# Vector work regrouped per tile into dots, shifts and mixes, first and last passes peeled from the loops, and the last tile's load, mix and store cut into pieces

A Trainium2 kernel in raw Bass, reviewed for correctness before it was run.

## The reference

~~~python
import numpy as np
import jax
import jax.numpy as jnp
def _softmax(x, axis=-1):
    return jax.nn.softmax(x, axis=axis)
def _gelu(x):
    return jax.nn.gelu(x, approximate=True)
def _silu(x):
    return jax.nn.silu(x)
def _sigmoid(x):
    return jax.nn.sigmoid(x)
def _layernorm(x, axis=-1, eps=1e-5):
    m = jnp.mean(x, axis=axis, keepdims=True)
    v = jnp.var(x, axis=axis, keepdims=True)
    return (x - m) / jnp.sqrt(v + eps)
def _scatter_add(tgt, idx, src, axis=0):
    return tgt.at[idx].add(src)
def _segment_sum(src, seg, n):
    return jax.ops.segment_sum(src, seg, n)
kernel_name = 'mk_rec_standalone_d1_rec_27464e'
def setup_inputs(seed: int = 0):
    np.random.seed(seed)
    _w = jnp.asarray
    def _rec_inputs():
        import jax
        import jax.numpy as jnp
        _rk = jax.random.key(seed)
        r_initial = -0.000125008 + 0.999885 * jax.random.normal(jax.random.fold_in(_rk, 1), (16384, 2048), jnp.float32)
        r_X = -1.52775e-05 + 0.999936 * jax.random.normal(jax.random.fold_in(_rk, 2), (16384, 2048), jnp.float32)
        return r_initial, r_X
    r_initial, r_X = _rec_inputs()
    def _L0_rec_setup():
        import jax, jax.numpy as jnp
        import numpy as np
        B, D = (16384, 2048)
        key = jax.random.key(seed)
        k1, k2, k3 = jax.random.split(key, 3)
        stdv = 1.0 / np.sqrt(D)
        initial = jax.random.normal(k1, (B, D), dtype=jnp.float32)
        X = jax.random.normal(k2, (B, D), dtype=jnp.float32)
        alphas = jax.random.uniform(k3, (D, 1), dtype=jnp.float32, minval=-stdv, maxval=stdv)
        bias = jnp.zeros((D,), dtype=jnp.float32)
        return {'initial': initial, 'X': X, 'alphas': alphas, 'bias': bias}
    _L0_rec_all = _L0_rec_setup()
    _L0_rec_in = {k: v for k, v in _L0_rec_all.items() if k in ('alphas', 'bias', )}
    del _L0_rec_all
    return {
        "r_initial": r_initial,
        "r_X": r_X,
        "L0_rec_alphas": _L0_rec_in["alphas"],
        "L0_rec_bias": _L0_rec_in["bias"],
    }
def reference(r_initial, r_X, L0_rec_alphas, L0_rec_bias):
    import jax
    import jax.numpy as jnp
    def _L0_rec_ref(initial, X, alphas, bias):
        import jax, jax.numpy as jnp
        import numpy as np
        B, D = (16384, 2048)
        scale = X @ alphas
        return initial * scale + X + bias
    y = _L0_rec_ref(r_initial, r_X, L0_rec_alphas, L0_rec_bias)
    return y
_drawn_inputs = setup_inputs
def setup_inputs(seed=0):
    import zlib
    import numpy as np
    out = dict(_drawn_inputs(seed))
    spreads = {'L0_rec_bias': (0.0, 0.1)}
    factors = {}
    for name, (base, spread) in spreads.items():
        noise = np.random.default_rng([zlib.crc32(name.encode()), seed]).standard_normal(out[name].shape)
        drawn = base * np.exp(spread * noise) if base else spread * noise
        out[name] = jnp.asarray(drawn.astype(out[name].dtype))
    for name, factor in factors.items():
        out[name] = (out[name] * factor).astype(out[name].dtype)
    return out
~~~

## The kernel before

This version passed the check below.

~~~python
from contextlib import ExitStack
import concourse.bass as bass
from concourse import mybir
from concourse.alu_op_type import AluOpType as ALU
F32 = mybir.dt.float32
PARTITIONS = 128
ROWS = 2
SLOTS = 4
BANK = 512
DMA_DONE = 16
def rec_scale_program(nc, initial, X, alphas, bias, out):
    B, D = X.shape
    TILE_ROWS = PARTITIONS * ROWS
    TILES = B // TILE_ROWS
    BANKS = D // BANK
    assert B % TILE_ROWS == 0 and D % BANK == 0 and TILES % SLOTS == 0 and 2 * BANKS <= 8
    PASSES = TILES // SLOTS
    with ExitStack() as ctx:
        def sbuf(name, shape):
            return ctx.enter_context(nc.sbuf_tensor(name, shape, F32))
        def sem(name):
            return ctx.enter_context(nc.semaphore(name))
        x_tiles = sbuf("x_tiles", [PARTITIONS, SLOTS, ROWS, D])
        init_tiles = sbuf("init_tiles", [PARTITIONS, SLOTS, ROWS, D])
        products = sbuf("products", [PARTITIONS, D])
        scales = sbuf("scales", [PARTITIONS, SLOTS, ROWS])
        ones = sbuf("ones", [1, PARTITIONS])
        alphas_row = sbuf("alphas_row", [1, D])
        bias_row = sbuf("bias_row", [1, D])
        alphas_all = ctx.enter_context(nc.psum_tensor("alphas_all", [PARTITIONS, D], F32))
        bias_all = ctx.enter_context(nc.psum_tensor("bias_all", [PARTITIONS, D], F32))
        alphas_loaded, bias_loaded = sem("alphas_loaded"), sem("bias_loaded")
        ones_ready = sem("ones_ready")
        alphas_spread, bias_spread = sem("alphas_spread"), sem("bias_spread")
        x_loaded = [sem(f"x_loaded{s}") for s in range(SLOTS)]
        init_loaded = [sem(f"init_loaded{s}") for s in range(SLOTS)]
        stored = [sem(f"stored{s}") for s in range(SLOTS)]
        dots_done = sem("dots_done")
        shifts_done = sem("shifts_done")
        mixes_done = sem("mixes_done")
        def x_dram(row0):
            return X[bass.ds(row0, TILE_ROWS), :].rearrange("(p r) d -> p r d", p=PARTITIONS)
        def init_dram(row0):
            return initial[bass.ds(row0, TILE_ROWS), :].rearrange("(p r) d -> p r d", p=PARTITIONS)
        def out_dram(row0):
            return out[bass.ds(row0, TILE_ROWS), :].rearrange("(p r) d -> p r d", p=PARTITIONS)
        block = ctx.enter_context(nc.Block())
        @block.sync
        def _(sp):
            sp.dma_start(alphas_row[:], alphas.rearrange("d a -> a d")).then_inc(alphas_loaded, DMA_DONE)
            sp.dma_start(bias_row[:], bias.rearrange("(a d) -> a d", a=1)).then_inc(bias_loaded, DMA_DONE)
            for s in range(SLOTS):
                sp.dma_start(x_tiles[:, s], x_dram(s * TILE_ROWS)).then_inc(x_loaded[s], DMA_DONE)
                sp.dma_start(init_tiles[:, s], init_dram(s * TILE_ROWS)).then_inc(init_loaded[s], DMA_DONE)
            with sp.Fori(1, PASSES) as n:
                for s in range(SLOTS):
                    row0 = n * (SLOTS * TILE_ROWS) + s * TILE_ROWS
                    sp.wait_ge(mixes_done, n * (SLOTS * ROWS) + (s + 1 - SLOTS) * ROWS)
                    sp.dma_start(x_tiles[:, s], x_dram(row0)).then_inc(x_loaded[s], DMA_DONE)
                    sp.wait_ge(stored[s], n * DMA_DONE)
                    sp.dma_start(init_tiles[:, s], init_dram(row0)).then_inc(init_loaded[s], DMA_DONE)
        @block.tensor
        def _(pe):
            pe.wait_ge(ones_ready, 1)
            pe.wait_ge(alphas_loaded, DMA_DONE)
            for b in range(BANKS):
                cols = slice(b * BANK, (b + 1) * BANK)
                nc.tensor.matmul(alphas_all[:, cols], ones[:], alphas_row[:, cols],
                                 start=True, stop=True).then_inc(alphas_spread, 1)
            pe.wait_ge(bias_loaded, DMA_DONE)
            for b in range(BANKS):
                cols = slice(b * BANK, (b + 1) * BANK)
                nc.tensor.matmul(bias_all[:, cols], ones[:], bias_row[:, cols],
                                 start=True, stop=True).then_inc(bias_spread, 1)
        @block.vector
        def _(dve):
            nc.vector.memset(ones[:], 1.0).then_inc(ones_ready, 1)
            dve.wait_ge(alphas_spread, BANKS)
            dve.wait_ge(bias_spread, BANKS)
            with dve.Fori(0, PASSES) as n:
                for s in range(SLOTS):
                    dve.wait_ge(x_loaded[s], n * DMA_DONE + DMA_DONE)
                    for r in range(ROWS):
                        done = n * (SLOTS * ROWS) + (s * ROWS + r)
                        nc.vector.tensor_tensor_reduce(
                            out=products[:], in0=x_tiles[:, s, r], in1=alphas_all[:], scale=1.0,
                            scalar=0.0, op0=ALU.mult, op1=ALU.add,
                            accum_out=scales[:, s, r:r + 1]).then_inc(dots_done, 1)
                        nc.vector.tensor_tensor(x_tiles[:, s, r], x_tiles[:, s, r], bias_all[:],
                                                ALU.add).then_inc(shifts_done, 1)
                        if r == 0:
                            dve.wait_ge(init_loaded[s], n * DMA_DONE + DMA_DONE)
                        dve.wait_ge(dots_done, done + 1)
                        dve.wait_ge(shifts_done, done + 1)
                        nc.vector.scalar_tensor_tensor(
                            out=init_tiles[:, s, r], in0=init_tiles[:, s, r],
                            scalar=scales[:, s, r:r + 1], in1=x_tiles[:, s, r],
                            op0=ALU.mult, op1=ALU.add).then_inc(mixes_done, 1)
        @block.scalar
        def _(act):
            with act.Fori(0, PASSES) as n:
                for s in range(SLOTS):
                    act.wait_ge(mixes_done, n * (SLOTS * ROWS) + (s + 1) * ROWS)
                    act.dma_start(out_dram(n * (SLOTS * TILE_ROWS) + s * TILE_ROWS),
                                  init_tiles[:, s]).then_inc(stored[s], DMA_DONE)
            for s in range(SLOTS):
                act.wait_ge(stored[s], PASSES * DMA_DONE)
_INS = ['r_initial', 'r_X', 'L0_rec_alphas', 'L0_rec_bias']
_OUTS = [((16384, 2048), 'float32')]
def kernel(**inputs):
    import numpy as _np
    import concourse.bacc as _bacc
    from concourse import mybir as _mybir
    from concourse.bass_utils import run_bass_kernel_spmd as _run
    nc = _bacc.Bacc("TRN2", target_bir_lowering=False, num_devices=1)
    arrays, args = {}, []
    for name in _INS:
        a = _np.ascontiguousarray(inputs[name])
        arrays[f"in_{name}_dram"] = a
        args.append(nc.dram_tensor(f"in_{name}_dram", a.shape, _mybir.dt.from_np(a.dtype), kind="ExternalInput").ap())
    for i, (shape, dtype) in enumerate(_OUTS):
        dt = _mybir.dt.from_np(_np.dtype(dtype))
        args.append(nc.dram_tensor(f"out_{i}_dram", shape, dt, kind="ExternalOutput").ap())
    rec_scale_program(nc, *args)
    r = _run(nc, [arrays], core_ids=[0])
    got = tuple(r.results[0][f"out_{i}_dram"] for i in range(len(_OUTS)))
    return got[0]
~~~

## The change

The kernel computes `initial * (X @ alphas) + X + bias` over 64 tiles of 256 rows in four rotating slots. This version lets the first dot products start as soon as alphas is spread over PSUM, without waiting for bias. It groups each tile's two dots, two shifts and two mixes so that waits on the Vector engine's own results fall behind other work. The last tile's `initial` load, mix and store are split into four pieces, so that the final store overlaps the remaining load and compute.

~~~diff
--- before.py
+++ after.py
@@ -6,24 +6,26 @@
 PARTITIONS = 128
 ROWS = 2
 SLOTS = 4
 BANK = 512
+PIECES = 2
 DMA_DONE = 16
 def rec_scale_program(nc, initial, X, alphas, bias, out):
     B, D = X.shape
     TILE_ROWS = PARTITIONS * ROWS
     TILES = B // TILE_ROWS
     BANKS = D // BANK
-    assert B % TILE_ROWS == 0 and D % BANK == 0 and TILES % SLOTS == 0 and 2 * BANKS <= 8
+    assert B % TILE_ROWS == 0 and D % BANK == 0 and D % PIECES == 0 and TILES % SLOTS == 0
+    assert 2 * BANKS <= 8
     PASSES = TILES // SLOTS
     with ExitStack() as ctx:
         def sbuf(name, shape):
             return ctx.enter_context(nc.sbuf_tensor(name, shape, F32))
         def sem(name):
             return ctx.enter_context(nc.semaphore(name))
         x_tiles = sbuf("x_tiles", [PARTITIONS, SLOTS, ROWS, D])
         init_tiles = sbuf("init_tiles", [PARTITIONS, SLOTS, ROWS, D])
-        products = sbuf("products", [PARTITIONS, D])
+        products = sbuf("products", [PARTITIONS, ROWS, D])
         scales = sbuf("scales", [PARTITIONS, SLOTS, ROWS])
         ones = sbuf("ones", [1, PARTITIONS])
         alphas_row = sbuf("alphas_row", [1, D])
         bias_row = sbuf("bias_row", [1, D])
@@ -33,33 +35,49 @@
         ones_ready = sem("ones_ready")
         alphas_spread, bias_spread = sem("alphas_spread"), sem("bias_spread")
         x_loaded = [sem(f"x_loaded{s}") for s in range(SLOTS)]
         init_loaded = [sem(f"init_loaded{s}") for s in range(SLOTS)]
+        last_init_loaded = [sem(f"last_init_loaded{i}") for i in range(ROWS * PIECES)]
+        last_stored = sem("last_stored")
+        last_mixes_done = sem("last_mixes_done")
         stored = [sem(f"stored{s}") for s in range(SLOTS)]
         dots_done = sem("dots_done")
         shifts_done = sem("shifts_done")
         mixes_done = sem("mixes_done")
-        def x_dram(row0):
-            return X[bass.ds(row0, TILE_ROWS), :].rearrange("(p r) d -> p r d", p=PARTITIONS)
-        def init_dram(row0):
-            return initial[bass.ds(row0, TILE_ROWS), :].rearrange("(p r) d -> p r d", p=PARTITIONS)
-        def out_dram(row0):
-            return out[bass.ds(row0, TILE_ROWS), :].rearrange("(p r) d -> p r d", p=PARTITIONS)
+        def tile_of(dram, row0):
+            return dram[bass.ds(row0, TILE_ROWS), :].rearrange("(p r) d -> p r d", p=PARTITIONS)
+        LAST = SLOTS - 1
+        LAST_ROW0 = (TILES - 1) * TILE_ROWS
+        PIECE = D // PIECES
+        def piece(c):
+            return slice(c * PIECE, (c + 1) * PIECE)
         block = ctx.enter_context(nc.Block())
         @block.sync
         def _(sp):
+            def load_again(n, s):
+                row0 = n * (SLOTS * TILE_ROWS) + s * TILE_ROWS
+                sp.wait_ge(mixes_done, n * (SLOTS * ROWS) + (s + 1 - SLOTS) * ROWS)
+                sp.dma_start(x_tiles[:, s], tile_of(X, row0)).then_inc(x_loaded[s], DMA_DONE)
+                sp.wait_ge(stored[s], n * DMA_DONE)
+                sp.dma_start(init_tiles[:, s], tile_of(initial, row0)).then_inc(init_loaded[s], DMA_DONE)
             sp.dma_start(alphas_row[:], alphas.rearrange("d a -> a d")).then_inc(alphas_loaded, DMA_DONE)
             sp.dma_start(bias_row[:], bias.rearrange("(a d) -> a d", a=1)).then_inc(bias_loaded, DMA_DONE)
             for s in range(SLOTS):
-                sp.dma_start(x_tiles[:, s], x_dram(s * TILE_ROWS)).then_inc(x_loaded[s], DMA_DONE)
-                sp.dma_start(init_tiles[:, s], init_dram(s * TILE_ROWS)).then_inc(init_loaded[s], DMA_DONE)
-            with sp.Fori(1, PASSES) as n:
+                sp.dma_start(x_tiles[:, s], tile_of(X, s * TILE_ROWS)).then_inc(x_loaded[s], DMA_DONE)
+                sp.dma_start(init_tiles[:, s], tile_of(initial, s * TILE_ROWS)).then_inc(init_loaded[s], DMA_DONE)
+            with sp.Fori(1, PASSES - 1) as n:
                 for s in range(SLOTS):
-                    row0 = n * (SLOTS * TILE_ROWS) + s * TILE_ROWS
-                    sp.wait_ge(mixes_done, n * (SLOTS * ROWS) + (s + 1 - SLOTS) * ROWS)
-                    sp.dma_start(x_tiles[:, s], x_dram(row0)).then_inc(x_loaded[s], DMA_DONE)
-                    sp.wait_ge(stored[s], n * DMA_DONE)
-                    sp.dma_start(init_tiles[:, s], init_dram(row0)).then_inc(init_loaded[s], DMA_DONE)
+                    load_again(n, s)
+            for s in range(SLOTS - 1):
+                load_again(PASSES - 1, s)
+            sp.wait_ge(mixes_done, (TILES - SLOTS) * ROWS)
+            sp.dma_start(x_tiles[:, LAST], tile_of(X, LAST_ROW0)).then_inc(x_loaded[LAST], DMA_DONE)
+            sp.wait_ge(stored[LAST], (PASSES - 1) * DMA_DONE)
+            for r in range(ROWS):
+                for c in range(PIECES):
+                    sp.dma_start(init_tiles[:, LAST, r, piece(c)],
+                                 tile_of(initial, LAST_ROW0)[:, r, piece(c)]).then_inc(
+                                     last_init_loaded[r * PIECES + c], DMA_DONE)
         @block.tensor
         def _(pe):
             pe.wait_ge(ones_ready, 1)
             pe.wait_ge(alphas_loaded, DMA_DONE)
@@ -73,39 +91,79 @@
                 nc.tensor.matmul(bias_all[:, cols], ones[:], bias_row[:, cols],
                                  start=True, stop=True).then_inc(bias_spread, 1)
         @block.vector
         def _(dve):
+            def dots(n, s):
+                dve.wait_ge(x_loaded[s], n * DMA_DONE + DMA_DONE)
+                for r in range(ROWS):
+                    nc.vector.tensor_tensor_reduce(
+                        out=products[:, r], in0=x_tiles[:, s, r], in1=alphas_all[:], scale=1.0,
+                        scalar=0.0, op0=ALU.mult, op1=ALU.add,
+                        accum_out=scales[:, s, r:r + 1]).then_inc(dots_done, 1)
+            def shifts(s):
+                for r in range(ROWS):
+                    nc.vector.tensor_tensor(x_tiles[:, s, r], x_tiles[:, s, r], bias_all[:],
+                                            ALU.add).then_inc(shifts_done, 1)
+            def mixes(n, s):
+                dve.wait_ge(init_loaded[s], n * DMA_DONE + DMA_DONE)
+                for r in range(ROWS):
+                    slices = n * (SLOTS * ROWS) + (s * ROWS + r + 1)
+                    dve.wait_ge(dots_done, slices)
+                    dve.wait_ge(shifts_done, slices)
+                    nc.vector.scalar_tensor_tensor(
+                        out=init_tiles[:, s, r], in0=init_tiles[:, s, r],
+                        scalar=scales[:, s, r:r + 1], in1=x_tiles[:, s, r],
+                        op0=ALU.mult, op1=ALU.add).then_inc(mixes_done, 1)
+            def mix_last():
+                dve.wait_ge(dots_done, TILES * ROWS)
+                dve.wait_ge(shifts_done, TILES * ROWS)
+                for r in range(ROWS):
+                    for c in range(PIECES):
+                        dve.wait_ge(last_init_loaded[r * PIECES + c], DMA_DONE)
+                        nc.vector.scalar_tensor_tensor(
+                            out=init_tiles[:, LAST, r, piece(c)], in0=init_tiles[:, LAST, r, piece(c)],
+                            scalar=scales[:, LAST, r:r + 1], in1=x_tiles[:, LAST, r, piece(c)],
+                            op0=ALU.mult, op1=ALU.add).then_inc(last_mixes_done, 1)
             nc.vector.memset(ones[:], 1.0).then_inc(ones_ready, 1)
             dve.wait_ge(alphas_spread, BANKS)
+            dots(0, 0)
             dve.wait_ge(bias_spread, BANKS)
-            with dve.Fori(0, PASSES) as n:
+            shifts(0)
+            mixes(0, 0)
+            for s in range(1, SLOTS):
+                dots(0, s)
+                shifts(s)
+                mixes(0, s)
+            with dve.Fori(1, PASSES - 1) as n:
                 for s in range(SLOTS):
-                    dve.wait_ge(x_loaded[s], n * DMA_DONE + DMA_DONE)
-                    for r in range(ROWS):
-                        done = n * (SLOTS * ROWS) + (s * ROWS + r)
-                        nc.vector.tensor_tensor_reduce(
-                            out=products[:], in0=x_tiles[:, s, r], in1=alphas_all[:], scale=1.0,
-                            scalar=0.0, op0=ALU.mult, op1=ALU.add,
-                            accum_out=scales[:, s, r:r + 1]).then_inc(dots_done, 1)
-                        nc.vector.tensor_tensor(x_tiles[:, s, r], x_tiles[:, s, r], bias_all[:],
-                                                ALU.add).then_inc(shifts_done, 1)
-                        if r == 0:
-                            dve.wait_ge(init_loaded[s], n * DMA_DONE + DMA_DONE)
-                        dve.wait_ge(dots_done, done + 1)
-                        dve.wait_ge(shifts_done, done + 1)
-                        nc.vector.scalar_tensor_tensor(
-                            out=init_tiles[:, s, r], in0=init_tiles[:, s, r],
-                            scalar=scales[:, s, r:r + 1], in1=x_tiles[:, s, r],
-                            op0=ALU.mult, op1=ALU.add).then_inc(mixes_done, 1)
+                    dots(n, s)
+                    shifts(s)
+                    mixes(n, s)
+            for s in range(SLOTS):
+                dots(PASSES - 1, s)
+                shifts(s)
+                if s < LAST:
+                    mixes(PASSES - 1, s)
+            mix_last()
         @block.scalar
         def _(act):
-            with act.Fori(0, PASSES) as n:
+            def store(n, s):
+                act.wait_ge(mixes_done, n * (SLOTS * ROWS) + (s + 1) * ROWS)
+                act.dma_start(tile_of(out, n * (SLOTS * TILE_ROWS) + s * TILE_ROWS),
+                              init_tiles[:, s]).then_inc(stored[s], DMA_DONE)
+            with act.Fori(0, PASSES - 1) as n:
                 for s in range(SLOTS):
-                    act.wait_ge(mixes_done, n * (SLOTS * ROWS) + (s + 1) * ROWS)
-                    act.dma_start(out_dram(n * (SLOTS * TILE_ROWS) + s * TILE_ROWS),
-                                  init_tiles[:, s]).then_inc(stored[s], DMA_DONE)
+                    store(n, s)
+            for s in range(SLOTS - 1):
+                store(PASSES - 1, s)
+            for r in range(ROWS):
+                for c in range(PIECES):
+                    act.wait_ge(last_mixes_done, r * PIECES + c + 1)
+                    act.dma_start(tile_of(out, LAST_ROW0)[:, r, piece(c)],
+                                  init_tiles[:, LAST, r, piece(c)]).then_inc(last_stored, DMA_DONE)
             for s in range(SLOTS):
-                act.wait_ge(stored[s], PASSES * DMA_DONE)
+                act.wait_ge(stored[s], (PASSES if s < LAST else PASSES - 1) * DMA_DONE)
+            act.wait_ge(last_stored, ROWS * PIECES * DMA_DONE)
 _INS = ['r_initial', 'r_X', 'L0_rec_alphas', 'L0_rec_bias']
 _OUTS = [((16384, 2048), 'float32')]
 def kernel(**inputs):
     import numpy as _np
~~~

## The check

The check is the build for the chip, then a run in the instruction-level simulator with its race detector on. The run must end, and the outputs must be finite and agree with the reference within bounds. The ways it can end:

A. it passes
B. a data race: two accesses to the same memory (SBUF, PSUM or DRAM) that nothing orders, a PSUM bank conflict among them
C. a semaphore race: a wait that different increments can meet, or an increment or clear that is not ordered with a wait and can change what the wait sees
D. deadlock or hang: instructions wait on each other for ever, whether the build finds the cycle, the simulator stops, or the run times out
E. NaN or inf turns up in an output or on the way
F. wrong values: finite, but they differ from the reference by more than the check allows
G. a read of memory that was never written or still holds another tile's data, or an access out of bounds
H. the build refuses the kernel: no space, an operand or instruction that the hardware rules do not allow, or a check of the builder such as low-precision accumulation
I. the chip stops the program with an error

## The review, before the run

Constants: TILES = 64, PASSES = 16, SLOTS = 4, ROWS = 2, BANKS = 4, LAST = 3, PIECE = 1024.

**Products and scales.** Both dots of a tile are now issued with no wait between them, so one `products` row buffer would be written twice unordered. `products[:, r]` gives each its own row. The next tile's dots come after `mixes(n, s)`, which waits `dots_done` up to `n*8 + s*2 + 2`, so both earlier writes are complete. This holds across the peel boundaries. After the last tile's dots, nothing writes `products` again. Each mix reads `scales` after its own `dots_done` wait, so the same-engine read after write is covered by a semaphore, as the Trainium skill's "VectorE: DVE Perf Modes" page requires.

**x_tiles.** `shifts` overwrites what `dots` read, with only engine order between them. The earlier passing version did the same with adjacent instructions. A mix reads the shifted row after `wait_ge(shifts_done, slices)`. A reload waits `mixes_done >= 8n + 2s - 6`, exactly the count after tile (n-1, s). The tail wait is `(TILES - SLOTS) * ROWS` = 120, which is tile 59, slot 3 of pass 14.

**init_tiles.** A reload waits `stored[s] >= 16n`. For the last tile, `stored[LAST]` must reach 240; the store loop runs passes 0 to 14 and gives 15 × 16 = 240. The four piece loads have one semaphore each, and `mix_last` waits on each before touching that piece. Pieces are disjoint column ranges, so stores, mixes and loads of different pieces may overlap.

**Counts.**
- `x_loaded[s]`: 16 loads, 256; `dots(15, s)` waits 256.
- `init_loaded[s]`: 256 for s < 3 and 240 for slot 3; `mixes(14, 3)` waits 240, and `mixes(15, 3)` is never called.
- `mixes_done`: 63 tiles × 2 = 126; the largest store wait is 15·8 + 6 = 126.
- `dots_done` and `shifts_done`: 128; `mix_last` waits `TILES * ROWS` = 128.
- `last_mixes_done`: 1 to 4 in (r, c) order on both engines.
- Final waits: `stored` is 256 for three slots and 240 for LAST; `last_stored` is 64.

`Fori(1, PASSES - 1)` covers 1 to 14, with the same exclusive end that the old loops relied on. No engine waits for a count that is never reached, and no cycle appears.

**Semaphore ambiguity.** `dots_done` can now be ahead of the waited value, but one in-order engine makes all the increments. The lagging waits on `mixes_done` already had this form. `last_stored` is shared by four DMAs in flight. The Trainium skill's "DMA: Bandwidth & Descriptors" page warns that a partial count on a shared semaphore does not identify one transfer. Here the only wait is for 4 × 16 = 64, which all four must complete to reach.

**PSUM.** `dots(0, 0)` may run while TensorE writes bias. Each tensor is 8 KiB per partition, so alphas and bias occupy four whole banks each and never share one. `wait_ge(bias_spread, BANKS)` precedes the first shift.

**Space and shapes.** SBUF use is 64 + 64 + 16 + 8 + 8 KiB plus about 0.5 KiB, roughly 161 KiB per partition against about 208 usable. There are 26 semaphores. Piece operands are `[128, 1024]` on both sides, and both SBUF inputs start at partition 0. `LAST_ROW0` is 16128, and 256 rows from there end at 16384.

**Numerics.** Each output element goes through the same fp32 operations; only the last mix is cut along columns.

**Least trusted place.** The four last-tile stores deserve the least trust. They are in flight together, their DRAM ranges interleave by row and column, and they share `last_stored`. Compared element by element the ranges are disjoint, and the full-count wait closes the semaphore question.

Chances: A 90%, B 4%, C 2%, D 1%, E 0.5%, F 0.5%, G 0.5%, H 1%, I 0.5%.

Forecast: A

## The result

The version passed the check.

## An earlier try

An earlier version of this change failed with a data race:

~~~text
RaceCondition: Single-core race (core 0)
WRITE(products) without proper synchronization with prior op WRITE(products) which is DVE instruction #2, but this WRITE is only synchronized with DVE instructions through #1.
Prior Instruction I-156 : DVE TENSOR_TENSOR_REDUCE wait:S[x_loaded0]>=16 out=[dt.float32@products_set:[[2048, 128], [1, 2048]], dt.float32@scales_set:[[8, 128], [1, 1]]] in=[dt.float32@x_tiles_set:[[16384, 128], [1, 2048]], dt.float32@alphas_all_set:[[2048, 128], [1, 2048]], 0, 1] isa_opcode=174 verify=True op_name=TENSOR_TENSOR_REDUCE rd1_en=True subdim=0 shape=CustomDveShape.TTSS imm2=0.0 row=1 perf_max=0 stateful=False 
Current Instruction I-157 : DVE TENSOR_TENSOR_REDUCE out=[dt.float32@products_set:[[2048, 128], [1, 2048]], dt.float32@scales_set+1:[[8, 128], [1, 1]]] in=[dt.float32@x_tiles_set+2048:[[16384, 128], [1, 2048]], dt.float32@alphas_all_set:[[2048, 128], [1, 2048]], 0, 1] isa_opcode=174 verify=True op_name=TENSOR_TENSOR_REDUCE rd1_en=True subdim=0 shape=CustomDveShape.TTSS imm2=0.0 row=1 perf_max=0 stateful=False 
~~~

From that version to this one:

~~~diff
--- before.py
+++ after.py
@@ -24,7 +24,7 @@
             return ctx.enter_context(nc.semaphore(name))
         x_tiles = sbuf("x_tiles", [PARTITIONS, SLOTS, ROWS, D])
         init_tiles = sbuf("init_tiles", [PARTITIONS, SLOTS, ROWS, D])
-        products = sbuf("products", [PARTITIONS, D])
+        products = sbuf("products", [PARTITIONS, ROWS, D])
         scales = sbuf("scales", [PARTITIONS, SLOTS, ROWS])
         ones = sbuf("ones", [1, PARTITIONS])
         alphas_row = sbuf("alphas_row", [1, D])
@@ -96,7 +96,7 @@
                 dve.wait_ge(x_loaded[s], n * DMA_DONE + DMA_DONE)
                 for r in range(ROWS):
                     nc.vector.tensor_tensor_reduce(
-                        out=products[:], in0=x_tiles[:, s, r], in1=alphas_all[:], scale=1.0,
+                        out=products[:, r], in0=x_tiles[:, s, r], in1=alphas_all[:], scale=1.0,
                         scalar=0.0, op0=ALU.mult, op1=ALU.add,
                         accum_out=scales[:, s, r:r + 1]).then_inc(dots_done, 1)
             def shifts(s):
~~~

## Why

**The two dots of a tile.** This is the place the runs decide. An earlier version differed only in the two lines of the last diff: `products` was `[PARTITIONS, D]`, and both dots wrote `out=products[:]`. It stopped with `WRITE(products) without proper synchronization with prior op WRITE(products)`.

The two instructions can be counted out. I-156 waits `S[x_loaded0]>=16`. With `n * DMA_DONE + DMA_DONE`, that value means n = 0 on slot 0, and the wait stands before the first dot, so r = 0. I-157 writes `scales_set+1` and reads `x_tiles_set+2048`, so it is r = 1 of the same tile. The memset is Vector instruction #1 and the first dot is #2. The second dot is known to follow only #1, because `wait_ge(alphas_spread, BANKS)` depends on `ones_ready`. Nothing between the dots waits for #2.

The kernel before the change also had a single `products` row, but `dve.wait_ge(dots_done, done + 1)` stood between one dot and the next. Grouping the dots moved that wait behind both of them. `products[:, r]` replaces it with separate memory, and the version passed with no other difference.

**The next tile's dots.** They write the same two rows again. `mixes(n, s)` first waits `dots_done` up to n·8 + s·2 + 2, which covers both dots of its tile. For tile (0, 0) the waits are 1 and 2, before `dots(0, 1)` issues. `mix_last` drops nothing here, since no dot follows it. Issuing the next tile's dots before this tile's mixes would reopen the race (not run).

**x_tiles.** A shift overwrites the row a dot read, with only Vector engine order between them. The passing kernel before had the same write after read. The mix's read of the shifted row is covered by `dve.wait_ge(shifts_done, slices)`, and a reload waits for `mixes_done`. The last X reload waits (64 − 4)·2 = 120, the count after pass 14.

**The last tile.** `stored[LAST]` receives 15 stores, so 240, which is what `(PASSES - 1) * DMA_DONE` asks. Waiting for `PASSES * DMA_DONE` there would never be met (not run). Each piece load has its own `last_init_loaded` semaphore. One shared semaphore with waits of 16, 32 and so on could be met by increments of several loads (not run). `last_stored` is shared, but its only wait is for 4·16 = 64, the full total.

**PSUM.** `dots(0, 0)` may read `alphas_all` while TensorE writes `bias_all`. Each takes 8 KiB of the 16 KiB in a partition, so the two fill disjoint halves of four banks. `dve.wait_ge(bias_spread, BANKS)` still stands before `shifts(0)`.

**Not settled.** The earlier try stopped at its first race, so by itself it says nothing about the later code; the pass does. No run leaves out the bias wait, the separate piece semaphores or the 240 wait. No timing is shown, so the intended gain is unproved.

## On a chip

No chip run is shown. The dots' reads and the shifts' overwrites of `x_tiles` rest on Vector engine order alone; the Trainium skill's "VectorE: DVE Perf Modes" page measures stale reads after a write on that engine, which this code guards with semaphores, but the text shown gives no measurement of a write after a read.

## The review in hindsight

The forecast was right, and the deciding step came first in the review: "Both dots of a tile are now issued with no wait between them, so one `products` row buffer would be written twice unordered." That is the race the earlier try reported. The review then closed the reuse by the next tile with the `dots_done` waits inside `mixes`, up to `n*8 + s*2 + 2`, which is what keeps two rows enough. It also worked out the tail counts (120, 240, 126, 64), where a peeled loop can go wrong.

One ranking is open to question. The "Least trusted place" was given to the four final stores, although their ranges are plainly disjoint and their only wait is for the full count. The thinner margin was `products`: it rests on both the row index and the position of `mixes` between two tiles' dots, and the one failing run shown, which lacked the row index, broke there.

## What to carry to other kernels

When instructions are regrouped to push waits later, list every wait that moved and every buffer it used to protect, including scratch outputs that nobody reads. For two Vector engine writes to the same scratch, look for a wait on the first one's completion or for separate memory; the race detector refused two such writes without either, even though both were on the Vector engine's queue. After adding a second buffer, check that the next round's writes are still behind a wait on the last one's.
